# Re-slotting the attention software pipeline: longer turn and value lags, separate slot tables for the first, middle and last tile, and the second value block moved into its own tile

A Trainium2 kernel in raw Bass, reviewed for correctness before it was run.

## The reference

~~~python
import numpy as np
import jax
import jax.numpy as jnp
def _softmax(x, axis=-1):
    return jax.nn.softmax(x, axis=axis)
def _gelu(x):
    return jax.nn.gelu(x, approximate=True)
def _silu(x):
    return jax.nn.silu(x)
def _sigmoid(x):
    return jax.nn.sigmoid(x)
def _layernorm(x, axis=-1, eps=1e-05):
    m = jnp.mean(x, axis=axis, keepdims=True)
    v = jnp.var(x, axis=axis, keepdims=True)
    return (x - m) / jnp.sqrt(v + eps)
def _scatter_add(tgt, idx, src, axis=0):
    return tgt.at[idx].add(src)
def _segment_sum(src, seg, n):
    return jax.ops.segment_sum(src, seg, n)
kernel_name = 'mk_adaln_attn_ffn_d1_seqx_r2_e4ecda'
def setup_inputs(seed: int=0):
    np.random.seed(seed)
    _w = jnp.asarray
    def _rec_inputs():
        import jax
        import jax.numpy as jnp
        _rk = jax.random.key(seed)
        x = -0.000125 + 0.9999 * jax.random.normal(jax.random.fold_in(_rk, 1), (2, 2048, 512), jnp.float32)
        _lenS = 2048 - jax.random.randint(jax.random.fold_in(_rk, 7), (2,), 0, max(1, 2048 // 4) + 1, jnp.int32)
        _lenS2 = 2048 - jax.random.randint(jax.random.fold_in(_rk, 8), (2,), 0, max(1, 2048 // 4) + 1, jnp.int32)
        cond_1024 = 0.00513981 + 1.0024 * jax.random.normal(jax.random.fold_in(_rk, 11), (2, 512), jnp.float32)
        return (x, cond_1024)
    x, cond_1024 = _rec_inputs()
    def _L0_cond_setup():
        import jax, jax.numpy as jnp
        import numpy as np
        IN_FEATURES = 512
        OUT_FEATURES = 512
        BATCH = 32
        SEQ = 512
        EPS = 1e-08
        key = jax.random.key(seed)
        k1, k2, k3 = jax.random.split(key, 3)
        Efou = jax.random.normal(k1, (BATCH, SEQ, IN_FEATURES), dtype=jnp.float32)
        y = jax.random.normal(k2, (BATCH, IN_FEATURES), dtype=jnp.float32)
        weight = jax.random.normal(k3, (IN_FEATURES, OUT_FEATURES), dtype=jnp.float32)
        return {'Efou': Efou, 'y': y, 'weight': weight}
    _L0_cond_all = _L0_cond_setup()
    _L0_cond_in = {k: v for k, v in _L0_cond_all.items() if k in ('weight',)}
    del _L0_cond_all
    def _L0_attn_setup():
        import jax, jax.numpy as jnp
        import numpy as np
        D_MODEL = 512
        N_HEADS = 16
        D_HEAD = D_MODEL // N_HEADS
        WIN = 128
        NEG_INF = -1e+30
        def _band_mask(nb: int):
            ti = jnp.arange(WIN)[:, None]
            tj = jnp.arange(2 * WIN)[None, :]
            base = (tj >= ti + 1) & (tj <= ti + WIN)
            first = base & (tj >= WIN)
            rest = jnp.broadcast_to(base, (nb - 1, WIN, 2 * WIN))
            return jnp.concatenate([first[None], rest], axis=0)
        key = jax.random.key(seed)
        k1, k2, k3 = jax.random.split(key, 3)
        B, L = (4, 2048)
        x = jax.random.normal(k1, (B, L, D_MODEL), dtype=jnp.float32)
        w_qkv = jax.random.normal(k2, (D_MODEL, 3 * D_MODEL), dtype=jnp.float32) * (1.0 / np.sqrt(D_MODEL))
        w_out = jax.random.normal(k3, (D_MODEL, D_MODEL), dtype=jnp.float32) * (1.0 / np.sqrt(D_MODEL))
        return {'x': x, 'w_qkv': w_qkv, 'w_out': w_out}
    _L0_attn_all = _L0_attn_setup()
    _L0_attn_in = {k: v for k, v in _L0_attn_all.items() if k in ('w_qkv', 'w_out')}
    del _L0_attn_all
    def _L0_cond2_setup():
        import jax, jax.numpy as jnp
        import numpy as np
        N, T, D, H = (128, 256, 512, 512)
        key = jax.random.key(seed)
        k1, k2, k3, k4 = jax.random.split(key, 4)
        x = jax.random.normal(k1, (N, T, D), dtype=jnp.float32)
        h0 = jax.random.normal(k2, (N, H), dtype=jnp.float32)
        Wx = jax.random.normal(k3, (D, H), dtype=jnp.float32) / np.sqrt(D)
        Wh = jax.random.normal(k4, (H, H), dtype=jnp.float32) / np.sqrt(H)
        b = jnp.zeros((H,), dtype=jnp.float32)
        return {'x': x, 'h0': h0, 'Wx': Wx, 'Wh': Wh, 'b': b}
    _L0_cond2_all = _L0_cond2_setup()
    _L0_cond2_in = {k: v for k, v in _L0_cond2_all.items() if k in ('Wx', 'Wh', 'b')}
    del _L0_cond2_all
    def _L0_ffn_setup():
        import jax, jax.numpy as jnp
        import numpy as np
        HIDDEN = 512
        INTER = 2048
        key = jax.random.key(seed)
        k1, k2, k3, k4, k5 = jax.random.split(key, 5)
        hidden_states = jax.random.normal(k1, (4, 1024, HIDDEN), dtype=jnp.float32)
        W1 = jax.random.normal(k2, (HIDDEN, INTER), dtype=jnp.float32) * (1.0 / np.sqrt(HIDDEN))
        b1 = jax.random.normal(k3, (INTER,), dtype=jnp.float32) * 0.02
        W2 = jax.random.normal(k4, (INTER, HIDDEN), dtype=jnp.float32) * (1.0 / np.sqrt(INTER))
        b2 = jax.random.normal(k5, (HIDDEN,), dtype=jnp.float32) * 0.02
        return {'hidden_states': hidden_states, 'W1': W1, 'b1': b1, 'W2': W2, 'b2': b2}
    _L0_ffn_all = _L0_ffn_setup()
    _L0_ffn_in = {k: v for k, v in _L0_ffn_all.items() if k in ('W1', 'b1', 'W2', 'b2')}
    del _L0_ffn_all
    return {'x': x, 'cond_1024': cond_1024, 'L0_cond_weight': _L0_cond_in['weight'], 'L0_attn_w_qkv': _L0_attn_in['w_qkv'], 'L0_attn_w_out': _L0_attn_in['w_out'], 'L0_cond2_Wx': _L0_cond2_in['Wx'], 'L0_cond2_Wh': _L0_cond2_in['Wh'], 'L0_cond2_b': _L0_cond2_in['b'], 'L0_ffn_W1': _L0_ffn_in['W1'], 'L0_ffn_b1': _L0_ffn_in['b1'], 'L0_ffn_W2': _L0_ffn_in['W2'], 'L0_ffn_b2': _L0_ffn_in['b2']}
def reference(x, cond_1024, L0_cond_weight, L0_attn_w_qkv, L0_attn_w_out, L0_cond2_Wx, L0_cond2_Wh, L0_cond2_b, L0_ffn_W1, L0_ffn_b1, L0_ffn_W2, L0_ffn_b2):
    import jax
    import jax.numpy as jnp
    def _L0_cond_ref(Efou, y, weight):
        import jax, jax.numpy as jnp
        import numpy as np
        IN_FEATURES = 512
        OUT_FEATURES = 512
        BATCH = 32
        SEQ = 512
        EPS = 1e-08
        scale = 1.0 / np.sqrt(np.float32(weight.shape[0]))
        ys = y * scale
        d = jax.lax.rsqrt(jnp.einsum('bi,io->bo', ys * ys, weight * weight) + EPS)
        out = jnp.einsum('bsi,io->bso', Efou * ys[:, None, :], weight) * d[:, None, :]
        return out
    def _L0_attn_ref(x, w_qkv, w_out):
        import jax, jax.numpy as jnp
        import numpy as np
        D_MODEL = 512
        N_HEADS = 16
        D_HEAD = D_MODEL // N_HEADS
        WIN = 128
        NEG_INF = -1e+30
        def _band_mask(nb: int):
            ti = jnp.arange(WIN)[:, None]
            tj = jnp.arange(2 * WIN)[None, :]
            base = (tj >= ti + 1) & (tj <= ti + WIN)
            first = base & (tj >= WIN)
            rest = jnp.broadcast_to(base, (nb - 1, WIN, 2 * WIN))
            return jnp.concatenate([first[None], rest], axis=0)
        B, L, D = x.shape
        nb = L // WIN
        qkv = (x @ w_qkv).reshape(B, L, 3, N_HEADS, D_HEAD)
        q, k, v = (qkv[:, :, 0], qkv[:, :, 1], qkv[:, :, 2])
        def to_blocks(t):
            return t.transpose(0, 2, 1, 3).reshape(B, N_HEADS, nb, WIN, D_HEAD)
        qb, kb, vb = (to_blocks(q), to_blocks(k), to_blocks(v))
        zero_blk = jnp.zeros_like(kb[:, :, :1])
        k_kv = jnp.concatenate([jnp.concatenate([zero_blk, kb[:, :, :-1]], axis=2), kb], axis=3)
        v_kv = jnp.concatenate([jnp.concatenate([zero_blk, vb[:, :, :-1]], axis=2), vb], axis=3)
        scale = 1.0 / np.sqrt(D_HEAD)
        scores = jnp.einsum('bhnqd,bhnkd->bhnqk', qb, k_kv) * scale
        scores = jnp.where(_band_mask(nb), scores, NEG_INF)
        attn = jax.nn.softmax(scores, axis=-1)
        ob = jnp.einsum('bhnqk,bhnkd->bhnqd', attn, v_kv)
        out = ob.reshape(B, N_HEADS, L, D_HEAD).transpose(0, 2, 1, 3).reshape(B, L, D)
        return out @ w_out
    def _L0_cond2_ref(x, h0, Wx, Wh, b):
        import jax, jax.numpy as jnp
        import numpy as np
        N, T, D, H = (128, 256, 512, 512)
        xp = jnp.einsum('ntd,dh->nth', x, Wx) + b
        def step(prev_h, xp_t):
            next_h = jnp.tanh(xp_t + prev_h @ Wh)
            return (next_h, next_h)
        _, h = jax.lax.scan(step, h0, jnp.swapaxes(xp, 0, 1))
        return jnp.swapaxes(h, 0, 1)
    def _L0_ffn_ref(hidden_states, W1, b1, W2, b2):
        import jax, jax.numpy as jnp
        import numpy as np
        HIDDEN = 512
        INTER = 2048
        h = jax.nn.relu(jnp.einsum('bsh,hi->bsi', hidden_states, W1) + b1)
        return jnp.einsum('bsi,ih->bsh', h, W2) + b2
    x = x + _L0_attn_ref(_L0_cond_ref(x, cond_1024, L0_cond_weight), L0_attn_w_qkv, L0_attn_w_out)
    x = x + _L0_ffn_ref(_L0_cond2_ref(x, cond_1024, L0_cond2_Wx, L0_cond2_Wh, L0_cond2_b), L0_ffn_W1, L0_ffn_b1, L0_ffn_W2, L0_ffn_b2)
    return x
_drawn_inputs = setup_inputs
def setup_inputs(seed=0):
    import zlib
    import numpy as np
    out = dict(_drawn_inputs(seed))
    spreads = {'L0_cond2_b': (0.0, 0.1)}
    factors = {'L0_ffn_b1': 4.463, 'L0_ffn_b2': 3.248}
    for name, (base, spread) in spreads.items():
        noise = np.random.default_rng([zlib.crc32(name.encode()), seed]).standard_normal(out[name].shape)
        drawn = base * np.exp(spread * noise) if base else spread * noise
        out[name] = jnp.asarray(drawn.astype(out[name].dtype))
    for name, factor in factors.items():
        out[name] = (out[name] * factor).astype(out[name].dtype)
    return out
~~~

## The kernel before

This version passed the check below.

Parts that the change does not touch are left out, as marked.

~~~python
from contextlib import ExitStack
import concourse.bass as bass
from concourse import mybir
P = 128
F32 = mybir.dt.float32
F32R = mybir.dt.float32r
I32 = mybir.dt.int32
I8 = mybir.dt.int8
ALU = mybir.AluOpType
ACT = mybir.ActivationFunctionType
AX_X = mybir.AxisListType.X
NEG_INF = -1e30
EPS = 1e-8
STATE_TOLERANCE = 2.0 ** -17
KB = 1024
SPLIT = ("xT", "x1T", "cT", "q", "k", "oT")
SBUF_FROM, SBUF_TO = 16512, 229344
class Item:
    def __init__(self, name):
        self.name, self.use, self.split = name, None, None
        self.kind, self.w = name.rstrip("_")[:-1], int(name.rstrip("_")[-1])
class Plan:
    def __init__(self, slots, first_use, first_half, first_split, use0=0, split0=0):
        self.slots, self.items = [[Item(name) for name in names] for names in slots], {}
        self.first_use, self.first_half, self.first_split = first_use, first_half, first_split
        self.begin = first_half + use0 // 2
        self.last = False
        use, split = use0, split0
        for row in self.slots:
            for item in row:
                self.items[item.name] = item
                if item.kind != "oT":
                    item.use, use = use, use + 1
                if item.kind in SPLIT:
                    item.split, split = split, split + 1
def block_kernel(nc, x, cond, w_cond, w_qkv, w_out, w_x, w_h, b_h, w1, b1, w2, b2, out):
    B, L, D = x.shape
    DC = D // P
    HEAD = 32
    GH = P // HEAD
    WIN = P
    TT = 2 * WIN
    BLK = TT // WIN
    NT = B * L // TT
    TPB = NT // B
    RUN = 32
    COLS = B * L // RUN
    CPB = COLS // B
    CPT = TT // RUN
    MAX_SWEEPS = CPB + 1
    F = w1.shape[1]
    FC = F // P
    TS = 4
    NF = RUN // TS
    HR = 4
    assert COLS == P and D == 512 and WIN == P and TPB % 2 == 0
    SCALE = float(HEAD) ** -0.5
    COND_SCALE = float(D) ** -0.5
    UNITS = BLK * DC
    x_tiles = x.rearrange("b l d -> (b l) d").rearrange("(n q p) d -> n p q d", q=BLK, p=P)
    out_by_run = out.rearrange("b l d -> (b l) d").rearrange("(p t) d -> p t d", t=RUN)
    residual = nc.dram_tensor("residual", (B * L, D), F32, kind="Internal").ap()
    res_tiles = residual.rearrange("(n q p) d -> n p q d", q=BLK, p=P)
    res_by_run = residual.rearrange("(p t) d -> p t d", t=RUN)
    xp_dram = nc.dram_tensor("xp_dram", (NT, P, DC * TT), F32, kind="Internal").ap()
    h_dram = nc.dram_tensor("h_dram", (RUN, P, DC * COLS), F32, kind="Internal").ap()
    def put(name, shape, at, dt=F32):
        n = 4
        for d in shape[1:]:
            n *= d
        assert SBUF_FROM + at + n <= SBUF_TO, (name, at + n)
        return nc.alloc_sbuf_tensor_at(name, shape, dt, offset=SBUF_FROM + at), at + n
    def pair(name, shape, at):
        hi, at = put(name + "_hi", shape, at, F32R)
        lo, at = put(name + "_lo", shape, at, F32R)
        return (hi, lo), at
    R1, R2 = 0, 64 * KB
    w_cond_s, a = pair("w_cond", [P, DC, D], R1)
# ... lines 79 to 167 left out
    with ExitStack() as ctx:
        def sem(name):
            return ctx.enter_context(nc.semaphore(name))
        ps = ctx.enter_context(nc.psum_tensor("ps", [P, 8, 512], F32))
# ... lines 172 to 230 left out
        y_full = sem("y_full")
        y_ready = sem("y_ready")
        res_back = sem("res_back")
        res_b2 = sem("res_b2")
        y_stored = [sem("y_stored0"), sem("y_stored1")]
        SET_IDENT, SET_Q, SET_ALL = 10, 12, 14
        parts = [(stage_probs, w_cond, w_cond_s, 0), (stage_k, w_qkv, w_qkv_s, D), (stage_own, w_qkv, w_qkv_s, 0),
                 (stage_v, w_qkv, w_qkv_s, 2 * D), (stage_probs, w_out, w_out_s, 0), (stage_own, w_x, w_x_s, 0)]
        parts = [(src[:, :, :], w.rearrange("(c p) n -> p c n", p=P)[:, :, at:at + D],
                  [t[:, :, at:at + D] for t in dst]) for src, w, dst, at in parts]
        STAGED_AFTER = {4: 1, 5: 3}
        WEIGHTS = len(parts)
        LAG_T, LAG_V = 3, 4
        CREDIT = 4
        SLOTS = UNITS + LAG_V
        FL = 2
        H_AT = 12
        MID = [["x1T0", "x1T1"], ["xp0"], ["xp1"], ["xT0", "xT1"], ["cT0"], ["cT1"], ["k0"], ["k1"],
               ["oT0", "q0"], ["q1", "out0"], ["v0"], ["oT1", "v1", "out1"]]
        OWN_ONLY = ("oT", "out")
        TURNS = ("xT", "x1T")
        uses = sum(Item(n).kind != "oT" for s in MID for n in s)
        splits = sum(Item(n).kind in SPLIT for s in MID for n in s)
        before = Plan([["xT0", "xT1"], ["cT0", "cT1"], ["k0", "k1"], ["q0", "q1"], ["v0", "v1"]], 0, 0, 0)
        U0, S0 = len(before.items) - 4, 8 - 2
        assert uses % 2 == 0 and U0 % 2 == 0
        def plan_of(n, kind):
            counts = (n * uses + U0, n * (uses // 2) + U0 // 2, n * splits + S0)
            if kind == "first":
                return Plan([[] if s < 3 else MID[s] for s in range(SLOTS)], *counts, use0=4, split0=2)
            if kind == "last":
                plan = Plan([MID[s] if s < 3 else [i for i in MID[s] if Item(i).kind in OWN_ONLY] for s in range(SLOTS)]
                            + [["x1T0_", "x1T1_"], ["xp0_", "xp1_"]], *counts)
                plan.last = True
                return plan
            return Plan(MID, *counts)
        def steps_before(n, half):
            return n * 2 * UNITS + half * (DC + 1)
        def emptied(eng, plan, name):
            use = plan.items[name].use
            eng.wait_ge(work_empty[use % 2], 1 + plan.first_half + use // 2 + 1)
        def all_tiles(eng, tile):
            tile(0, 0, "first", 0)
            with eng.Fori(0, (NT - 2) // 2) as it:
                tile(it * 2 + 1, 1, "mid", it + 1)
                tile(it * 2 + 2, 0, "mid", it + 1)
            tile(NT - 1, 1, "last", NT // 2)
        def scores_of(par, u):
            all_s = score_bank[u % 2].rearrange("p b (h k) -> p (b h) k", h=2)
            first, second = all_s[:, :, 0:P], all_s[:, :, P:2 * P]
            return (all_s, second, first) if par == 0 and u < DC else (all_s, first, second)
        LAST = plan_of(NT - 1, "last")
        block = ctx.enter_context(nc.Block())
        @block.sync
        def _(sp):
# ... lines 286 to 298 left out
            def store_xp(plan, name, n):
                emptied(sp, plan, name)
                sp.dma_start(xp_dram[bass.ds(n, 1)].rearrange("n p f -> (n p) f"),
                             xp_stage[:, :, :].rearrange("p c t -> p (c t)")).then_inc(xp_out, 16)
            def tile(n, par, kind, load):
                plan = plan_of(n, kind)
                if kind == "mid":
                    store_xp(plan, "xp1", n - 1)
                emptied(sp, plan, "out1")
                sp.dma_start(res_tiles[bass.ds(n, 1)].rearrange("n p q d -> (n p) q d"), x1_nat[:, :, :])\
                    .then_inc(res_out, 16)
                if load:
                    sp.dma_start(x_nat[par][:, :, :], x_tiles[bass.ds(n + 2, 1)].rearrange("n p q d -> (n p) q d"))\
                        .then_inc(x_in[par], 16)
            tile(0, 0, "first", True)
            with sp.Fori(0, (NT - 4) // 2) as it:
                tile(it * 2 + 1, 1, "mid", True)
                tile(it * 2 + 2, 0, "mid", True)
            tile(NT - 3, 1, "mid", True)
            tile(NT - 2, 0, "mid", False)
            mid = plan_of(NT - 2, "mid")
            sp.wait_ge(work_full, mid.first_use + mid.items["v1"].use + 1)
            def load_xp(n):
                sp.dma_start(xp[:, :, n * CPT:(n + 1) * CPT, :],
                             xp_dram[n].rearrange("p (c n t) -> p c n t", c=DC, t=RUN)).then_inc(xp_in, 16)
            sp.dma_start(w_h_sb[:, :, :], w_h.rearrange("(c p) n -> p c n", p=P)).then_inc(w_h_in, 16)
            sp.wait_ge(xp_out, 16 + 16 * (NT - 2))
            for n in range(NT - 2):
                load_xp(n)
            tile(NT - 1, 1, "last", False)
            sp.wait_ge(res_out, 16 + 16 * NT)
            def load_h(n, signal):
                sp.dma_start(h_in_sb[:, :, :, :].rearrange("p t c n -> p t (c n)"),
                             h_dram[bass.ds(n * TS, TS)].rearrange("t p f -> p t f")).then_inc(signal, 16)
# ... lines 333 to 336 left out
            with sp.While(lambda: sp.snap(again)):
# ... lines 338 to 344 left out
                EARLY = 5
# ... lines 346 to 357 left out
            sp.wait_ge(scan_over, 1)
            def ffn_tile(n, first, last):
                if first:
                    sp.wait_ge(w2_lo, FC)
                sp.wait_ge(y_ready, 1 + n * TS)
# ... lines 363 to 378 left out
        def _(gp):
            nc.gpsimd.memset(ident[:, :], 0.0).then_inc(setup_gps, 1)
            nc.gpsimd.memset(own_mask[:, :], 1.0).then_inc(setup_gps, 1)
            nc.gpsimd.memset(prev_mask[:, :], 1.0).then_inc(setup_gps, 1)
            nc.gpsimd.memset(own_pred[:, :], 1).then_inc(setup_gps, 1)
            nc.gpsimd.memset(ones[:, :], 1.0).then_inc(setup_gps, 1)
            nc.gpsimd.memset(v_nat[:, 3, :], 0.0).then_inc(setup_gps, 1)
            gp.wait_ge(setup_gps, 6)
            nc.gpsimd.affine_select(out=ident[:, :], in_=ident[:, :], compare_op=ALU.not_equal, fill=1.0,
                                    base=0, pattern=[[-1, P]], channel_multiplier=1).then_inc(setup_gps, 1)
            nc.gpsimd.affine_select(out=own_mask[:, :], in_=own_mask[:, :], compare_op=ALU.is_ge, fill=0.0,
                                    base=0, pattern=[[1, P]], channel_multiplier=-1).then_inc(setup_gps, 1)
            nc.gpsimd.affine_select(out=prev_mask[:, :], in_=prev_mask[:, :], compare_op=ALU.is_ge, fill=0.0,
                                    base=-1, pattern=[[-1, P]], channel_multiplier=1).then_inc(setup_gps, 1)
            nc.gpsimd.affine_select(out=own_pred[:, :], in_=own_pred[:, :], compare_op=ALU.is_ge, fill=0,
                                    base=0, pattern=[[-1, P]], channel_multiplier=1).then_inc(setup_gps, 1)
            for t in q_one:
                nc.gpsimd.memset(t[:, :, :, :].bitcast(F32), 0.0).then_inc(setup_gps, 1)
            gp.wait_ge(w_lo, 4)
            for t in kT:
                nc.gpsimd.memset(t[:, :, 3, :].bitcast(F32), 0.0).then_inc(setup_gps, 1)
            def tile(n, par, kind, half):
                for u in range(UNITS):
                    gp.wait_ge(inv_ready, n * UNITS + u + 1)
                    nc.gpsimd.tensor_tensor(probs[u % 4][:, :, :], probs[u % 4][:, :, :],
                                            row_inv[:, u % 4, :].unsqueeze(2).to_broadcast([P, GH, P]),
                                            ALU.mult).then_inc(norm_done, 1)
            all_tiles(gp, tile)
            emptied(gp, LAST, "xp1_")
            gp.wait_ge(res_out, 16 + 16 * NT)
            gp.wait_ge(xp_out, 16 + 16 * (NT - 2))
            gp.dma_start(b2_rows[:, :], b2.rearrange("(a n) -> a n", a=1).to_broadcast([P, D])).then_inc(b2_in, 16)
            for k in range(2):
# ... lines 412 to 433 left out
        def _(act):
            for b in range(B):
                act.dma_start(cond_T[:, :, b], cond[b].rearrange("(c p) -> p c", p=P),
                              allow_slow_non_contiguous=True).then_inc(cond_in, 16)
            act.dma_start(bh_T[:, :], b_h.rearrange("(c p) -> p c", p=P), allow_slow_non_contiguous=True).then_inc(biases_in, 16)
            act.dma_start(b1_T[:, :], b1.rearrange("(c p) -> p c", p=P), allow_slow_non_contiguous=True).then_inc(biases_in, 16)
            act.nop().then_inc(exp_done, CREDIT)
            act.nop().then_inc(h_done, DC)
# ... lines 442 to 448 left out
            def full(plan, item):
                act.wait_ge(work_full, plan.first_use + item.use + 1)
            def emit(plan, item, n, par):
                name, w = item.kind, item.w
                if name == "oT":
                    act.wait_ge(pv_done, CREDIT + n * UNITS + (w + 1) * DC)
                    nc.scalar.activation(oT[0][:, :, :], o_bank, ACT.Copy).then_inc(split_hi, 1)
                    return
                if name == "out":
# ... lines 458 to 470 left out
                elif name == "x1T":
                    nc.scalar.activation(xT[0][:, 2 * w:2 * w + 2, :], bank.rearrange("p (c t) -> p c t", c=2),
                                         ACT.Copy).then_inc(split_hi, 1)
                elif name == "q":
                    for r in range(GH):
                        rows = slice(r * HEAD, (r + 1) * HEAD)
                        last = nc.scalar.activation(q_one[0][rows, r, 2 * w:2 * w + 2, :],
                                                    bank[rows, :].rearrange("p (g t) -> p g t", g=2), ACT.Copy)
                    last.then_inc(split_hi, 1)
                elif name == "k":
                    nc.scalar.activation(kT[0][:, 2 * w:2 * w + 2, 2 * par:2 * par + 2, :],
                                         bank.rearrange("p (g s t) -> p g s t", g=2, s=2), ACT.Copy)\
                        .then_inc(split_hi, 1)
                elif name == "v":
                    nc.scalar.activation(v_nat[:, 2 * par + w, :], bank, ACT.Copy).then_inc(work_empty[item.use % 2], 1)
                elif name == "xp":
                    if w == 0 and not plan.last:
                        act.wait_ge(xp_out, 16 * n)
                    for j in range(2):
                        c = 2 * w + j
                        if plan.last:
                            k = NT - 1 if item.name[-1] == "_" else NT - 2
                            dst = xp[:, c, k * CPT:(k + 1) * CPT, :].rearrange("p n t -> p (n t)")
                        else:
                            dst = xp_stage[:, c, :]
                        last = nc.scalar.activation(dst, bank[:, j * TT:(j + 1) * TT], ACT.Identity,
                                                    bias=bh_T[:, c:c + 1])
                    last.then_inc(work_empty[item.use % 2], 1)
            act.wait_ge(now_set, 1)
            act.wait_ge(biases_in, 32)
            for i, row in enumerate(before.slots):
                if i == 2:
                    for part in (1, 2, 3):
                        w_part(part)
                    act.wait_ge(w_lo, 4)
                if i == 3:
                    act.wait_ge(setup_gps, SET_Q)
                for item in row:
                    emit(before, item, 0, 0)
            w_part(4)
            w_part(5)
            act.wait_ge(setup_gps, SET_ALL)
            def tile(n, par, kind, half):
                plan = plan_of(n, kind)
                for s in range(len(plan.slots)):
                    row = plan.slots[s]
                    if s == 3 and kind != "last":
                        act.wait_ge(now_set, n + 2)
                    if row and row[0].name[:2] == "oT":
                        emit(plan, row[0], n, par)
                        row = row[1:]
                    for item in row:
                        if item.kind in TURNS:
                            emit(plan, item, n, 1 - par)
                    if s < UNITS:
                        U = n * UNITS + s
                        act.wait_ge(max_ready, U + 1)
                        act.wait_ge(turn_done, CREDIT + U + 1 - 4)
                        for r in range(GH):
                            last = nc.scalar.activation(
                                probs[s % 4][:, r, :], scores_of(par, s)[1][:, r, :], ACT.Exp,
                                bias=neg_max[:, s % 4, r:r + 1], scale=SCALE, accum_out=row_sum[:, s % 4, r:r + 1])
                        last.then_inc(exp_done, 1)
                    for item in row:
                        if item.kind in TURNS:
                            continue
                        emit(plan, item, n, 1 - par)
            all_tiles(act, tile)
            act.wait_ge(flag_ready, 1)
            sweep, again = act.alloc_register("act_sweep"), act.alloc_register("act_again")
            act.reg_mov(sweep, 0)
            act.reg_mov(again, 1)
            with act.While(lambda: act.snap(again)):
                s = act.snap(sweep, min_val=0, max_val=MAX_SWEEPS)
                with act.Fori(0, RUN // HR) as tr:
                    for j in range(HR):
                        G = s * RUN + tr * HR + j
                        act.wait_ge(h_out[j], 16 + (s * (RUN // HR) + tr) * 16)
                        for m in range(DC):
# ... lines 550 to 554 left out
            act.wait_ge(scan_over, 1)
            def h_part(n, par, first=False):
                if not first:
                    act.wait_ge(h_in, n * 16)
                nc.scalar.activation(h_s[par][0][:, :, :, :].rearrange("p t c n -> p (t c n)"),
                                     h_in_sb[:, :, :, :].rearrange("p t c n -> p (t c n)"), ACT.Copy).then_inc(h_hi, 1)
            def ffn_tile(n, par, first, last):
                for m in range(FC):
                    if first and m < FC // 2:
                        if m == 0:
                            act.wait_ge(w2_in, 16 * FC)
# ... lines 566 to 569 left out
                    nc.scalar.activation(hid_tmp[m % 2][:, :], ps[:, m % 4, :], ACT.Relu, bias=b1_T[:, m:m + 1])\
                        .then_inc(relu_done, 1)
                    if m == H_AT and not last:
                        if first:
                            act.wait_ge(w2_lo, FC)
                        h_part(n + 1, 1 - par)
            h_part(0, 0, True)
            ffn_tile(0, 0, True, False)
            with act.Fori(0, (NF - 2) // 2) as it:
                ffn_tile(it * 2 + 1, 1, False, False)
# ... lines 580 to 582 left out
        def _(dve):
# ... lines 584 to 623 left out
            def lo_part(plan, item, n, par):
                name, w = item.kind, item.w
                if name == "out":
                    dve.wait_ge(work_full, plan.first_use + item.use + 1)
                    if w == 0:
                        dve.wait_ge(res_out, 16 + n * 16)
                    nc.vector.tensor_tensor(x1_nat[:, w, :], work_bank[item.use % 2], x_nat[par][:, w, :], ALU.add)\
                        .then_inc(work_empty[item.use % 2], 1)
                    return
                if item.split is None:
                    return
                dve.wait_ge(split_hi, plan.first_split + item.split + 1)
                if name == "oT":
                    nc.vector.tensor_tensor(oT[1][:, :, :], o_bank, oT[0][:, :, :].bitcast(F32), ALU.subtract)\
# ... lines 638 to 654 left out
                else:
                    dst, factor = (xT, ys_now) if name == "xT" else (cT, demod_now)
                    for j in range(2):
                        c = 2 * w + j
                        last = nc.vector.scalar_tensor_tensor(
                            out=dst[1][:, c, :], in0=bank[:, j * TT:(j + 1) * TT], scalar=factor[:, c:c + 1],
                            in1=dst[0][:, c, :].bitcast(F32), op0=ALU.mult, op1=ALU.subtract)
                last.then_inc(work_empty[item.use % 2], 1)
            for i, row in enumerate(before.slots):
                if i == 2:
                    for part in (1, 2, 3):
                        w_rest(part)
                if i == 3:
                    dve.wait_ge(setup_gps, SET_Q)
                for item in row:
                    lo_part(before, item, 0, 0)
            w_rest(4)
            w_rest(5)
            dve.wait_ge(setup_gps, SET_ALL)
            def tile(n, par, kind, half):
                plan = plan_of(n, kind)
                count = [0]
                def own(ins):
# ... lines 678 to 682 left out
                def max_of(u):
                    dve.wait_ge(scores_done, n * UNITS + u + 1)
                    _, prev, own_s = scores_of(par, u)
                    if par == 0 and u < DC:
                        own(nc.vector.tensor_scalar(prev, prev, before_now[:, 0:1], None, ALU.add))
                    dve.sem_inc(select_gate, 1)
# ... lines 689 to 692 left out
                def invert(u):
                    dve.wait_ge(exp_done, CREDIT + n * UNITS + u + 1)
                    nc.vector.reciprocal(row_inv[:, u % 4, :], row_sum[:, u % 4, :]).then_inc(inv_ready, 1)
                def mask(u):
                    dve.wait_ge(turn_done, CREDIT + n * UNITS + u + 1)
                    dve.wait_ge(pv_done, CREDIT + n * UNITS + u - 1)
                    nc.vector.tensor_tensor(own_T[u % 2][:, :, :], turn_bank,
                                            own_mask[:, :].unsqueeze(1).to_broadcast([P, GH, P]), ALU.mult)
                    nc.vector.tensor_tensor(prev_T[u % 2][:, :, :], turn_bank,
                                            prev_mask[:, :].unsqueeze(1).to_broadcast([P, GH, P]), ALU.mult)\
                        .then_inc(masked, 1)
                for s in range(len(plan.slots)):
                    row = plan.slots[s]
                    if s == 3 and kind != "last":
                        nc.vector.tensor_copy(ys_now[:, :], ys_tile[:, bass.ds(n + 1, 1), :].rearrange("p b c -> p (b c)"))
                        nc.vector.tensor_copy(demod_now[:, :], demod_tile[:, bass.ds(n + 1, 1), :].rearrange("p b c -> p (b c)"))\
                            .then_inc(now_set, 1)
                        dve.wait_ge(now_set, n + 2)
                    if row and row[0].name[:2] == "oT":
                        lo_part(plan, row[0], n, par)
                        row = row[1:]
                    if s < UNITS:
                        max_of(s)
                    for item in row:
                        if item.kind in TURNS:
                            lo_part(plan, item, n, 1 - par)
                    if 0 <= s - 1 < UNITS:
                        invert(s - 1)
                    if 0 <= s - LAG_T < UNITS:
                        mask(s - LAG_T)
                    for item in row:
                        if item.kind not in TURNS:
                            lo_part(plan, item, n, par if item.kind == "out" else 1 - par)
            all_tiles(dve, tile)
            emptied(dve, LAST, "xp1_")
            dve.wait_ge(res_out, 16 + 16 * NT)
            dve.wait_ge(xp_out, 16 + 16 * (NT - 2))
            then(nc.vector.memset(starts[:, :, :], 0.0))
            for b in range(B):
                last = nc.vector.tensor_copy(starts[:, :, b * CPB:b * CPB + 1], cond_T[:, :, b:b + 1])
            then(last)
            nc.vector.tensor_copy(states[:, HR - 1, :, :], starts[:, :, :]).then_inc(flag_ready, 1)
            dve.wait_ge(xp_in, 16 * (NT - 2))
            sweep, again = dve.alloc_register("dve_sweep"), dve.alloc_register("dve_again")
            dve.reg_mov(sweep, 0)
            dve.reg_mov(again, 1)
            with dve.While(lambda: dve.snap(again)):
                s = dve.snap(sweep, min_val=0, max_val=MAX_SWEEPS)
                with dve.Fori(0, RUN // HR) as tr:
                    for j in range(HR):
                        G = s * RUN + tr * HR + j
# ... lines 744 to 749 left out
                STEPS = B + 4
# ... lines 751 to 803 left out
            with dve.Fori(0, (NF - 2) // 2) as it:
                ffn_tile(it * 2 + 1, 1, False)
                ffn_tile(it * 2 + 2, 0, False)
            ffn_tile(NF - 1, 1, True)
        @block.tensor
        def _(pe):
            for j in range(2):
                pe.nop().then_inc(work_empty[j], 1)
            pe.nop().then_inc(turn_done, CREDIT)
            pe.nop().then_inc(pv_done, CREDIT)
# ... lines 814 to 822 left out
            pe.wait_ge(setup_dve, 3)
            pe.wait_ge(setup_gps, SET_IDENT)
            def three(dst, a, b, first, last):
                nc.tensor.matmul(dst, a[0], b[0], start=first, stop=False)
                nc.tensor.matmul(dst, a[0], b[1], start=False, stop=False)
                return nc.tensor.matmul(dst, a[1], b[0], start=False, stop=last)
            def turn(bank, src, w):
                for j in range(2):
                    for q in range(BLK):
                        c = 2 * w + j
                        last = nc.tensor.transpose(bank[:, j * TT + q * P:j * TT + (q + 1) * P],
                                                   src[:, q, c * P:(c + 1) * P], ident[:, :])
                return last
            def product(bank, weight, col, src, w):
                for j in range(2):
                    c = col + (2 * w + j) * P
                    for k in range(DC):
                        last = three(bank[:, j * TT:(j + 1) * TT], [p[:, k, c:c + P] for p in weight],
                                     [p[:, k, :] for p in src], k == 0, k == DC - 1)
                return last
            def rows(bank, src, q, weight, col):
                for k in range(DC):
                    last = three(bank, [p[:, k, q * P:(q + 1) * P] for p in src],
                                 [p[:, k, col:col + D] for p in weight], k == 0, k == DC - 1)
                return last
            def emit(plan, item, par, half):
                name, w, bank = item.kind, item.w, work_bank[item.use % 2]
                pe.wait_ge(work_empty[item.use % 2], 1 + plan.first_half + item.use // 2)
                if name == "xT":
                    if w == 0:
                        pe.wait_ge(x_in[par], 16 * (half + 1))
                    last = turn(bank, x_nat[par], w)
                elif name == "cT":
                    if w == 0:
                        emptied(pe, plan, "xT1")
                    last = product(bank, w_cond_s, 0, xT, w)
                elif name == "q":
                    last = product(bank, w_qkv_s, 0, cT, w)
                elif name == "k":
                    if w == 0:
                        emptied(pe, plan, "cT1")
                    last = product(bank, w_qkv_s, D, cT, w)
                elif name == "v":
                    last = rows(bank, cT, w, w_qkv_s, 2 * D)
                elif name == "out":
                    last = rows(bank, oT, 0, w_out_s, 0)
                elif name == "x1T":
                    if w == 0 and item.name == "x1T0_":
                        emptied(pe, plan, "out1")
                    elif w == 0:
                        pe.wait_ge(work_empty[1], 1 + plan.begin)
                    last = turn(bank, x1_nat, w)
                elif name == "xp":
                    if w == 0:
                        emptied(pe, plan, item.name.replace("xp0", "x1T1"))
                    last = product(bank, w_x_s, 0, xT, w)
                last.then_inc(work_full, 1)
            for row in before.slots:
                for item in row:
                    if item.name == "cT0":
                        pe.wait_ge(w_lo, 1)
                    if item.name in ("k0", "q0", "v0"):
                        pe.wait_ge(w_lo, 2 + ("k0", "q0", "v0").index(item.name))
                    emit(before, item, 0, 0)
            def tile(n, par, kind, half):
                plan = plan_of(n, kind)
                def scores(u):
                    q, g = divmod(u, DC)
                    slot = 2 * par + q
                    if u == 0:
                        pe.wait_ge(work_empty[0], 1 + plan.begin)
                        if kind == "first":
                            pe.wait_ge(setup_gps, SET_ALL)
                    pe.wait_ge(exp_done, CREDIT + n * UNITS + u - 1)
                    both = slice(0, 4, 3) if slot == 0 else slice(slot - 1, slot + 1)
                    for r in range(GH):
                        last = three(scores_of(par, u)[0][:, r, :].rearrange("p (s k) -> p s k", s=2),
                                     [t[:, r, g, q * P:(q + 1) * P] for t in q_one], [t[:, g, both, :] for t in kT],
                                     True, True)
                    last.then_inc(scores_done, 1)
                def turn_probs(u):
                    pe.wait_ge(norm_done, n * UNITS + u + 1)
                    pe.wait_ge(masked, 1 + n * UNITS + u)
                    for r in range(GH):
                        last = nc.tensor.transpose(turn_bank[:, r, :], probs[u % 4][:, r, :], ident[:, :])
                    last.then_inc(turn_done, 1)
                def probs_v(u):
                    q, g = divmod(u, DC)
                    slot = 2 * par + q
                    if u == 0:
                        pe.wait_ge(work_empty[1], 1 + plan.begin)
                    pe.wait_ge(masked, 1 + n * UNITS + u + 1)
                    if g == 0:
                        pe.wait_ge(o_ready, 1 + n * BLK + q)
                    for probs_T, s, first in ((prev_T, (slot - 1) % 4, True), (own_T, slot, False)):
                        for r in range(GH):
                            cols = slice(g * P + r * HEAD, g * P + (r + 1) * HEAD)
                            last = nc.tensor.matmul(o_bank[r * HEAD:(r + 1) * HEAD, g, :], v_nat[:, s, cols],
                                                    probs_T[u % 2][:, r, :], start=first, stop=not first,
                                                    tile_position=(0, r * HEAD))
                    last.then_inc(pv_done, 1)
                for s in range(len(plan.slots)):
                    if s < UNITS:
                        scores(s)
                    for item in plan.slots[s]:
                        if item.kind in TURNS:
                            emit(plan, item, 1 - par, half)
                    if 0 <= s - LAG_T < UNITS:
                        turn_probs(s - LAG_T)
                    late = s - LAG_V == DC
                    if 0 <= s - LAG_V < UNITS and not late:
                        probs_v(s - LAG_V)
                    for item in plan.slots[s]:
                        if item.kind == "oT" or item.kind in TURNS:
                            continue
                        if item.kind == "out":
                            pe.wait_ge(o_ready, 1 + n * BLK + item.w + 1)
                            if kind == "first":
                                pe.wait_ge(w_lo, WEIGHTS)
                        emit(plan, item, 1 - par, half)
                    if late:
                        probs_v(s - LAG_V)
            all_tiles(pe, tile)
            pe.wait_ge(w_h_in, 16)
            pe.wait_ge(flag_ready, 1)
            sweep, again = pe.alloc_register("pe_sweep"), pe.alloc_register("pe_again")
            pe.reg_mov(sweep, 0)
            pe.reg_mov(again, 1)
            order = [(m, k) for m in (0, 1) for k in range(DC - 1)] + [(0, DC - 1), (1, DC - 1)] + \
                    [(m, k) for m in range(2, DC) for k in range(DC)]
            with pe.While(lambda: pe.snap(again)):
                s = pe.snap(sweep, min_val=0, max_val=MAX_SWEEPS)
                with pe.Fori(0, RUN // HR) as tr:
                    for j in range(HR):
                        G = s * RUN + tr * HR + j
# ... lines 958 to 966 left out
                pe.wait_ge(off_ready, s + 1)
                nc.tensor.matmul(ps[0:1, 0, 0:1], off[:, :], ones[:, :], start=True, stop=True).then_inc(count_ready, 1)
                pe.wait_ge(flag_ready, s + 2)
                pe.reg_add(sweep, sweep, 1)
                pe.reg_load(again, sweep_on[0:1, 0:1])
            pe.wait_ge(w1_lo, DC)
            def ffn_tile(n, par, first):
                for i in range(FC + FL):
                    if i < FC:
# ... lines 976 to 1005 left out
_INS = ["x", "cond_1024", "L0_cond_weight", "L0_attn_w_qkv", "L0_attn_w_out", "L0_cond2_Wx", "L0_cond2_Wh",
        "L0_cond2_b", "L0_ffn_W1", "L0_ffn_b1", "L0_ffn_W2", "L0_ffn_b2"]
def kernel(**inputs):
# ... lines 1009 to 1014 left out
    for name in _INS:
        a = _np.ascontiguousarray(inputs[name])
        arrays[f"in_{name}_dram"] = a
        args.append(nc.dram_tensor(f"in_{name}_dram", a.shape, _mybir.dt.from_np(a.dtype), kind="ExternalInput").ap())
    out = nc.dram_tensor("out_dram", inputs["x"].shape, _mybir.dt.float32, kind="ExternalOutput").ap()
# ... lines 1020 to 1023 left out
~~~

## The change

The change lengthens the lags between scores, probability transposes and the value product (`LAG_T, LAG_V = 4, 5`), so the tensor engine waits less on the softmax chain. Each kind of tile gets its own slot table (`FIRST`, `MID`, `ENDING`). The second value block of a tile is deferred to the start of that tile as `v1_`, and both output projections go in the final slot of the first and middle tiles, so one of them can fill the gap while the last attention block is split. Use and split counters are now derived from the plans, and waits already implied by the work-bank handshake are dropped.

~~~diff
--- before.py
+++ after.py
@@ -19,21 +19,21 @@
     def __init__(self, name):
         self.name, self.use, self.split = name, None, None
         self.kind, self.w = name.rstrip("_")[:-1], int(name.rstrip("_")[-1])
 class Plan:
-    def __init__(self, slots, first_use, first_half, first_split, use0=0, split0=0):
+    def __init__(self, slots, rounds, round_splits, use0, split0):
         self.slots, self.items = [[Item(name) for name in names] for names in slots], {}
-        self.first_use, self.first_half, self.first_split = first_use, first_half, first_split
-        self.begin = first_half + use0 // 2
+        self.first_use, self.rounds, self.first_split, self.use0 = 2 * rounds, rounds, round_splits, use0
         self.last = False
         use, split = use0, split0
-        for row in self.slots:
+        for s, row in enumerate(self.slots):
             for item in row:
-                self.items[item.name] = item
+                self.items[item.name], item.slot = item, s
                 if item.kind != "oT":
                     item.use, use = use, use + 1
                 if item.kind in SPLIT:
                     item.split, split = split, split + 1
+        self.uses, self.splits = use - use0, split - split0
 def block_kernel(nc, x, cond, w_cond, w_qkv, w_out, w_x, w_h, b_h, w1, b1, w2, b2, out):
     B, L, D = x.shape
     DC = D // P
     HEAD = 32
@@ -239,37 +239,41 @@
         parts = [(src[:, :, :], w.rearrange("(c p) n -> p c n", p=P)[:, :, at:at + D],
                   [t[:, :, at:at + D] for t in dst]) for src, w, dst, at in parts]
         STAGED_AFTER = {4: 1, 5: 3}
         WEIGHTS = len(parts)
-        LAG_T, LAG_V = 3, 4
+        LAG_T, LAG_V = 4, 5
         CREDIT = 4
         SLOTS = UNITS + LAG_V
         FL = 2
         H_AT = 12
-        MID = [["x1T0", "x1T1"], ["xp0"], ["xp1"], ["xT0", "xT1"], ["cT0"], ["cT1"], ["k0"], ["k1"],
-               ["oT0", "q0"], ["q1", "out0"], ["v0"], ["oT1", "v1", "out1"]]
-        OWN_ONLY = ("oT", "out")
+        MID = [["v1_", "x1T0", "x1T1"], [], ["xp0"], ["xp1"], ["xT0", "xT1"], ["cT0"], ["cT1"], ["k0"],
+               ["oT0", "k1"], ["q0"], ["q1"], ["v0"], ["oT1", "out0", "out1"]]
+        FIRST = [["xT0", "xT1"], ["cT0"], ["cT1"], [], ["k0"], ["k1"], [], [],
+                 ["oT0", "q0"], ["q1"], ["v0"], [], ["oT1", "out0", "out1"]]
+        ENDING = [["v1_", "x1T0", "x1T1"], [], ["xp0"], [], [], ["xp1"], [], [],
+                  ["oT0"], ["out0"], [], [], ["oT1", "out1"], ["x1T0_", "x1T1_"], ["xp0_", "xp1_"]]
+        BEFORE = [["xT0", "xT1"], ["cT0", "cT1"], ["k0", "k1"], ["q0", "q1"], ["v0", "v1"]]
         TURNS = ("xT", "x1T")
-        uses = sum(Item(n).kind != "oT" for s in MID for n in s)
-        splits = sum(Item(n).kind in SPLIT for s in MID for n in s)
-        before = Plan([["xT0", "xT1"], ["cT0", "cT1"], ["k0", "k1"], ["q0", "q1"], ["v0", "v1"]], 0, 0, 0)
-        U0, S0 = len(before.items) - 4, 8 - 2
-        assert uses % 2 == 0 and U0 % 2 == 0
+        before = Plan(BEFORE, 0, 0, 0, 0)
+        first = Plan(FIRST, 0, 0, before.uses, before.splits)
+        mid = Plan(MID, 0, 0, 0, 0)
+        USE0 = before.uses + first.uses - mid.uses
+        SPLIT0 = before.splits + first.splits - mid.splits
+        assert mid.uses % 2 == 0 and len(MID) == len(FIRST) == SLOTS
         def plan_of(n, kind):
-            counts = (n * uses + U0, n * (uses // 2) + U0 // 2, n * splits + S0)
             if kind == "first":
-                return Plan([[] if s < 3 else MID[s] for s in range(SLOTS)], *counts, use0=4, split0=2)
-            if kind == "last":
-                plan = Plan([MID[s] if s < 3 else [i for i in MID[s] if Item(i).kind in OWN_ONLY] for s in range(SLOTS)]
-                            + [["x1T0_", "x1T1_"], ["xp0_", "xp1_"]], *counts)
-                plan.last = True
-                return plan
-            return Plan(MID, *counts)
+                return first
+            plan = Plan(ENDING if kind == "last" else MID, n * (mid.uses // 2), n * mid.splits, USE0, SPLIT0)
+            plan.last = kind == "last"
+            return plan
         def steps_before(n, half):
             return n * 2 * UNITS + half * (DC + 1)
         def emptied(eng, plan, name):
             use = plan.items[name].use
-            eng.wait_ge(work_empty[use % 2], 1 + plan.first_half + use // 2 + 1)
+            eng.wait_ge(work_empty[use % 2], 1 + plan.rounds + use // 2 + 1)
+        def last_emptied(eng, plan):
+            use = plan.use0 - 1
+            eng.wait_ge(work_empty[use % 2], 1 + plan.rounds + use // 2 + 1)
         def all_tiles(eng, tile):
             tile(0, 0, "first", 0)
             with eng.Fori(0, (NT - 2) // 2) as it:
                 tile(it * 2 + 1, 1, "mid", it + 1)
@@ -315,10 +319,9 @@
                 tile(it * 2 + 1, 1, "mid", True)
                 tile(it * 2 + 2, 0, "mid", True)
             tile(NT - 3, 1, "mid", True)
             tile(NT - 2, 0, "mid", False)
-            mid = plan_of(NT - 2, "mid")
-            sp.wait_ge(work_full, mid.first_use + mid.items["v1"].use + 1)
+            sp.wait_ge(work_full, LAST.first_use + LAST.items["v1_"].use + 1)
             def load_xp(n):
                 sp.dma_start(xp[:, :, n * CPT:(n + 1) * CPT, :],
                              xp_dram[n].rearrange("p (c n t) -> p c n t", c=DC, t=RUN)).then_inc(xp_in, 16)
             sp.dma_start(w_h_sb[:, :, :], w_h.rearrange("(c p) n -> p c n", p=P)).then_inc(w_h_in, 16)
@@ -513,16 +516,18 @@
             def tile(n, par, kind, half):
                 plan = plan_of(n, kind)
                 for s in range(len(plan.slots)):
                     row = plan.slots[s]
-                    if s == 3 and kind != "last":
+                    if kind != "last" and s == plan.items["xT0"].slot:
                         act.wait_ge(now_set, n + 2)
                     if row and row[0].name[:2] == "oT":
                         emit(plan, row[0], n, par)
                         row = row[1:]
-                    for item in row:
-                        if item.kind in TURNS:
-                            emit(plan, item, n, 1 - par)
+                    if s > 0 or kind == "first":
+                        for item in row:
+                            if item.kind in TURNS:
+                                emit(plan, item, n, 1 - par)
+                        row = [item for item in row if item.kind not in TURNS]
                     if s < UNITS:
                         U = n * UNITS + s
                         act.wait_ge(max_ready, U + 1)
                         act.wait_ge(turn_done, CREDIT + U + 1 - 4)
@@ -531,11 +536,9 @@
                                 probs[s % 4][:, r, :], scores_of(par, s)[1][:, r, :], ACT.Exp,
                                 bias=neg_max[:, s % 4, r:r + 1], scale=SCALE, accum_out=row_sum[:, s % 4, r:r + 1])
                         last.then_inc(exp_done, 1)
                     for item in row:
-                        if item.kind in TURNS:
-                            continue
-                        emit(plan, item, n, 1 - par)
+                        emit(plan, item, n, par if item.name == "v1_" else 1 - par)
             all_tiles(act, tile)
             act.wait_ge(flag_ready, 1)
             sweep, again = act.alloc_register("act_sweep"), act.alloc_register("act_again")
             act.reg_mov(sweep, 0)
@@ -702,9 +705,9 @@
                                             prev_mask[:, :].unsqueeze(1).to_broadcast([P, GH, P]), ALU.mult)\
                         .then_inc(masked, 1)
                 for s in range(len(plan.slots)):
                     row = plan.slots[s]
-                    if s == 3 and kind != "last":
+                    if kind != "last" and s == plan.items["xT0"].slot:
                         nc.vector.tensor_copy(ys_now[:, :], ys_tile[:, bass.ds(n + 1, 1), :].rearrange("p b c -> p (b c)"))
                         nc.vector.tensor_copy(demod_now[:, :], demod_tile[:, bass.ds(n + 1, 1), :].rearrange("p b c -> p (b c)"))\
                             .then_inc(now_set, 1)
                         dve.wait_ge(now_set, n + 2)
@@ -846,9 +849,9 @@
                                  [p[:, k, col:col + D] for p in weight], k == 0, k == DC - 1)
                 return last
             def emit(plan, item, par, half):
                 name, w, bank = item.kind, item.w, work_bank[item.use % 2]
-                pe.wait_ge(work_empty[item.use % 2], 1 + plan.first_half + item.use // 2)
+                pe.wait_ge(work_empty[item.use % 2], 1 + plan.rounds + item.use // 2)
                 if name == "xT":
                     if w == 0:
                         pe.wait_ge(x_in[par], 16 * (half + 1))
                     last = turn(bank, x_nat[par], w)
@@ -869,9 +872,9 @@
                 elif name == "x1T":
                     if w == 0 and item.name == "x1T0_":
                         emptied(pe, plan, "out1")
                     elif w == 0:
-                        pe.wait_ge(work_empty[1], 1 + plan.begin)
+                        last_emptied(pe, plan)
                     last = turn(bank, x1_nat, w)
                 elif name == "xp":
                     if w == 0:
                         emptied(pe, plan, item.name.replace("xp0", "x1T1"))
@@ -888,12 +891,10 @@
                 plan = plan_of(n, kind)
                 def scores(u):
                     q, g = divmod(u, DC)
                     slot = 2 * par + q
-                    if u == 0:
-                        pe.wait_ge(work_empty[0], 1 + plan.begin)
-                        if kind == "first":
-                            pe.wait_ge(setup_gps, SET_ALL)
+                    if u == 0 and kind == "first":
+                        pe.wait_ge(setup_gps, SET_ALL)
                     pe.wait_ge(exp_done, CREDIT + n * UNITS + u - 1)
                     both = slice(0, 4, 3) if slot == 0 else slice(slot - 1, slot + 1)
                     for r in range(GH):
                         last = three(scores_of(par, u)[0][:, r, :].rearrange("p (s k) -> p s k", s=2),
@@ -908,10 +909,12 @@
                     last.then_inc(turn_done, 1)
                 def probs_v(u):
                     q, g = divmod(u, DC)
                     slot = 2 * par + q
-                    if u == 0:
-                        pe.wait_ge(work_empty[1], 1 + plan.begin)
+                    if u == 0 and kind == "first":
+                        last_emptied(pe, plan)
+                    elif u == 0:
+                        emptied(pe, plan, "v1_")
                     pe.wait_ge(masked, 1 + n * UNITS + u + 1)
                     if g == 0:
                         pe.wait_ge(o_ready, 1 + n * BLK + q)
                     for probs_T, s, first in ((prev_T, (slot - 1) % 4, True), (own_T, slot, False)):
@@ -920,29 +923,26 @@
                             last = nc.tensor.matmul(o_bank[r * HEAD:(r + 1) * HEAD, g, :], v_nat[:, s, cols],
                                                     probs_T[u % 2][:, r, :], start=first, stop=not first,
                                                     tile_position=(0, r * HEAD))
                     last.then_inc(pv_done, 1)
-                for s in range(len(plan.slots)):
+                for s, row in enumerate(plan.slots):
                     if s < UNITS:
                         scores(s)
-                    for item in plan.slots[s]:
-                        if item.kind in TURNS:
+                    for item in row:
+                        if item.kind in TURNS or item.name == "v1_":
                             emit(plan, item, 1 - par, half)
                     if 0 <= s - LAG_T < UNITS:
                         turn_probs(s - LAG_T)
-                    late = s - LAG_V == DC
-                    if 0 <= s - LAG_V < UNITS and not late:
+                    if 0 <= s - LAG_V < UNITS:
                         probs_v(s - LAG_V)
-                    for item in plan.slots[s]:
-                        if item.kind == "oT" or item.kind in TURNS:
+                    for item in row:
+                        if item.kind == "oT" or item.kind in TURNS or item.name == "v1_":
                             continue
                         if item.kind == "out":
                             pe.wait_ge(o_ready, 1 + n * BLK + item.w + 1)
                             if kind == "first":
                                 pe.wait_ge(w_lo, WEIGHTS)
                         emit(plan, item, 1 - par, half)
-                    if late:
-                        probs_v(s - LAG_V)
             all_tiles(pe, tile)
             pe.wait_ge(w_h_in, 16)
             pe.wait_ge(flag_ready, 1)
             sweep, again = pe.alloc_register("pe_sweep"), pe.alloc_register("pe_again")
~~~

## The check

The check is the build for the chip, then a run in the instruction-level simulator with its race detector on. The run must end, and the outputs must be finite and agree with the reference within bounds. The ways it can end:

A. it passes
B. a data race: two accesses to the same memory (SBUF, PSUM or DRAM) that nothing orders, a PSUM bank conflict among them
C. a semaphore race: a wait that different increments can meet, or an increment or clear that is not ordered with a wait and can change what the wait sees
D. deadlock or hang: instructions wait on each other for ever, whether the build finds the cycle, the simulator stops, or the run times out
E. NaN or inf turns up in an output or on the way
F. wrong values: finite, but they differ from the reference by more than the check allows
G. a read of memory that was never written or still holds another tile's data, or an access out of bounds
H. the build refuses the kernel: no space, an operand or instruction that the hardware rules do not allow, or a check of the builder such as low-precision accumulation
I. the chip stops the program with an error

## The review, before the run

**Counters.** `before` has 10 uses and 8 splits, `FIRST` 11 and 10, `MID` 16 and 12. So `USE0` = 5 and `SPLIT0` = 6. Tile 1 then starts at use 16+5 = 21 = 10+11 and split 12+6 = 18 = 8+10, which is correct. Adding the even `2 * rounds` keeps bank parity. The wait `1 + plan.rounds + item.use // 2` counts every earlier use of that bank. `last_emptied` names use 9 for the first tile (`v1`) and use 4 afterwards (the previous `out1`), both right.

**Dropped wait in `scores(0)`.** q and k must be fully split. In `FIRST` and `MID`, `v0` (use 18) waits for `q0` (16), and `out0` (19) waits for `q1` (17). k0 and k1 are older in the same banks. In `before`, `v0` and `v1` do the same. Safe.

**`v1_`.** ACT writes `v_nat[:, 2 * par + w, :]` with the tile's own `par`. The old contents of that slot were last read by the previous tile's units 0–3, which precede the `v1_` matmul on PE. cT is overwritten only from slot 5. `probs_v(0)` waits on `emptied(pe, plan, "v1_")`, and v0 is covered by `out1`'s bank wait. SP's wait before reloading weight space moved to `LAST.items["v1_"]`, which is still after the last use of cT. Safe.

**xT, x1T, cT, kT, q.** The cT, k and xp products wait for their source's second half by name and for its first half through their bank; the q and v products follow `k0`'s wait in PE order. Overwrites follow the readers in PE order. In `FIRST`, k0 at slot 4 writes kT slots 2–3 after scores 0–3 have read zero slot 3. Safe.

**Rings.** `exp(s)` needs the turn of s−4, which PE issues in slot s after `scores(s)` and any TURNS item. From slot 4 on, those items do not wait on `exp(s)`. ACT takes `v1_` and x1T after `exp(0)`. `mask(u)` waits for `pv_done` of u−2. No cycle found. `ys_now` is rewritten only after DVE has waited on the splits of its last ACT readers.

**oT: least trust.** oT is one hi/lo pair, not two buffers. ACT writes all of it with `nc.scalar.activation(oT[0][:, :, :], o_bank, ACT.Copy)`. DVE writes all of `oT[1]`. Both output projections read the same columns through `rows(bank, oT, 0, w_out_s, 0)`.

In the old table `out0` stood in slot 9 and `oT1` in slot 11. PE therefore finished reading oT for `out0` before it issued unit 7's `probs_v`, and ACT's wait on `pv_done` protected the buffer implicitly. `ENDING` keeps that order (`out0` slot 9, `oT1` slot 12).

`FIRST` and `MID` now end in `["oT1", "out0", "out1"]`. In slot 12, with n = 0:
- PE issues `probs_v(7)`, raising `pv_done` to 4+8 = 12.
- PE then emits `out0`. It waits for `o_ready` ≥ 1+0+0+1 = 2, which `oT0` already supplied in slot 8. The q1 bank wait is also met, so twelve matmuls start reading oT hi and lo.
- ACT's `oT1` waits only for `pv_done` ≥ `CREDIT + n * UNITS + (w + 1) * DC` = 12, then overwrites `oT[0]`. DVE follows on `oT[1]` after `split_hi`.

ACT and DVE never wait for `out0`'s `work_full` before writing, and PE's `o_ready` wait concerns only the first block. The overwrite by `oT1` and the reads by `out0` start from the same event and overlap. The Trainium architecture page says engines run in parallel and are ordered only by semaphores; none stands here. `out0` could also mix block 0 with block 1, giving wrong rows, but the unordered access comes first, in tile 0.

`out1` is properly held by `o_ready` ≥ 3.

**Build and numerics.** Shapes, dtypes, allocations and matmul flags are unchanged. `plan.items["xT0"]` is not looked up for the last tile.

Chances: A 5%, B 84%, C 2%, D 3%, E 0.5%, F 4%, G 0.5%, H 0.5%, I 0.5%

Forecast: B

## The result

The version failed with a data race.

~~~text
RaceCondition: Single-core race (core 0)
WRITE(oT_hi_81) without proper synchronization with prior op READ(oT_hi_81) which is PE instruction #550, but this WRITE is only synchronized with PE instructions through #548.
Prior Instruction I-4059 :  PE Matmult out=[dt.float32@ps_set+512:[[4096, 128], [1, 512]]] in=[dt.float32r@w_out_lo_54_set:[[2048, 128], [1, 512]], dt.float32r@oT_hi_81_set:[[512, 128], [1, 128]]] start_tensor_calc=False stop_tensor_calc=False tile_size=(128, 128) tile_position=(0, 0) 
Current Instruction I-934 : ACT Activation wait:S[pv_done]>=12 out=[dt.float32r@oT_hi_81_set:[[512, 128], [1, 512]]] in=[dt.float32@ps_set+3584:[[4096, 128], [1, 512]], 0, 1, 0] func=ActivationFunctionType.Copy  update:S[split_hi]++1
~~~

## The repair

A later version passed the same check. Against the failing version:

~~~diff
--- before.py
+++ after.py
@@ -240,21 +240,21 @@
                   [t[:, :, at:at + D] for t in dst]) for src, w, dst, at in parts]
         STAGED_AFTER = {4: 1, 5: 3}
         WEIGHTS = len(parts)
         LAG_T, LAG_V = 4, 5
         CREDIT = 4
         SLOTS = UNITS + LAG_V
         FL = 2
         H_AT = 12
         MID = [["v1_", "x1T0", "x1T1"], [], ["xp0"], ["xp1"], ["xT0", "xT1"], ["cT0"], ["cT1"], ["k0"],
-               ["oT0", "k1"], ["q0"], ["q1"], ["v0"], ["oT1", "out0", "out1"]]
+               ["oT0", "k1"], ["q0"], ["q1"], ["out0"], ["oT1", "v0", "out1"]]
         FIRST = [["xT0", "xT1"], ["cT0"], ["cT1"], [], ["k0"], ["k1"], [], [],
-                 ["oT0", "q0"], ["q1"], ["v0"], [], ["oT1", "out0", "out1"]]
+                 ["oT0", "q0"], ["q1"], [], ["out0"], ["oT1", "v0", "out1"]]
         ENDING = [["v1_", "x1T0", "x1T1"], [], ["xp0"], [], [], ["xp1"], [], [],
                   ["oT0"], ["out0"], [], [], ["oT1", "out1"], ["x1T0_", "x1T1_"], ["xp0_", "xp1_"]]
         BEFORE = [["xT0", "xT1"], ["cT0", "cT1"], ["k0", "k1"], ["q0", "q1"], ["v0", "v1"]]
         TURNS = ("xT", "x1T")
         before = Plan(BEFORE, 0, 0, 0, 0)
         first = Plan(FIRST, 0, 0, before.uses, before.splits)
         mid = Plan(MID, 0, 0, 0, 0)
         USE0 = before.uses + first.uses - mid.uses
         SPLIT0 = before.splits + first.splits - mid.splits
~~~

## Why

**The fault.** `oT` is one hi/lo pair that holds the attention output of block 0 and then of block 1 of a tile. For each block ACT rewrites all of the hi half with `nc.scalar.activation(oT[0][:, :, :], o_bank, ACT.Copy)`. Its only guard is `act.wait_ge(pv_done, CREDIT + n * UNITS + (w + 1) * DC)`. That wait says unit `(w + 1) * DC - 1` has been accumulated. It says something about `out0`'s reads of `oT` only if PE issues `out0` before that unit's `probs_v`.

Before the change that order held. `MID` had `out0` in slot 9, and unit 7 came in slot 11 (7 + `LAG_V` 4). The change sets `LAG_V` to 5, so unit 7 comes in slot 12, and `FIRST` and `MID` now end in `["oT1", "out0", "out1"]`. In slot 12 PE runs `probs_v(s - LAG_V)` first and then the row's items, so `out0` follows unit 7.

**The message by numbers.**
- `wait:S[pv_done]>=12` is `CREDIT` 4 + 0·8 + 2·4, so n = 0 and w = 1. This is `oT1` of the first tile.
- The PE read takes `w_out_lo` with `oT_hi` and has both start and stop false. Inside `three` that is the second matmul, `nc.tensor.matmul(dst, a[0], b[1], start=False, stop=False)`.
- `before` uses numbers 0–9. In `FIRST`, `v0` is 18, `out0` is 19 and `out1` is 20, so `out0` takes `work_bank[1]`. The output at `ps_set+512` fits bank 1, though the definition of `work_bank` is left out.

`probs_v(7)` raises `pv_done` to 12 and releases ACT. PE goes straight on to `out0`, whose `o_ready` wait asks for 2, the count that `oT0` accounts for. The reads for `out0` and the overwrite for `oT1` then follow the same event with nothing between them. DVE's write of `oT[1]` hangs on ACT's `split_hi`, so by the code it is no better ordered; the run stopped before reporting it. `MID` ends with the same row, so by the code every middle tile has the same race; no run shows that.

**The repair.** The lines that cure it put `out0` in slot 11 in both `FIRST` and `MID`. There PE issues `probs_v(6)`, then `out0`, and only in slot 12 `probs_v(7)`. The TensorE page states that matmuls start and end in program order, so `pv_done` = 12 now implies that `out0` has read `oT`. This is real ordering through the existing semaphore and does not merely silence the check. `ENDING` had `out0` in slot 9 already and is not touched.

Moving `v0` to slot 12 is not what removes the race. `v0` reads `cT` and writes `v_nat`, so it can stand between `oT1` and `out1`, giving PE work that does not need `oT` while the split runs. The swap gives `out0` number 18 and `v0` number 19. The totals of uses and splits are unchanged, so `USE0`, `SPLIT0` and the bank parity of the other items stay as they were. Moving only `out0` to slot 11 should also cure the race (not run). So should an added ACT wait on `out0`'s `work_full` before the `oT1` copy (not run).

**Not settled.** The message does not print what PE instructions #548 and #549 are. #548 as the end of `probs_v(7)` fits the order but is not shown. How many output rows would have been wrong is not shown either.

## On a chip

It could do harm on a chip, depending on timing: ACT can overwrite `oT` with block 1 while PE is still reading block 0 for `out0`, giving finite but wrong rows in `x1_nat` with no semaphore to prevent it. This rests on the code's waits and on the Trainium architecture overview, which says that engines run in parallel and that unsynchronised access to the same memory is a real hazard. No chip run is shown.

## The review in hindsight

The review named the fault and the letter. The deciding step was to take `oT` as a single buffer and ask what held `oT1`'s overwrite behind `out0`'s reads. It found that the old protection was implicit in PE order, then put in numbers: ACT "waits only for `pv_done` ≥ `CREDIT + n * UNITS + (w + 1) * DC` = 12". The tool printed that same wait, on the same tensor.

It also compared the three tables separately and saw that `ENDING` keeps the safe order. The repair confirms this by leaving that table alone.

One step was left unsaid. The claim that the old order protected the buffer needs matmuls to complete in program order, because after its initial credit `pv_done` is raised only by the last matmul of each `probs_v`. The review speaks of PE having "finished reading" before issuing, without giving that ground. The conclusion is unaffected.

## What to carry to other kernels

When a software pipeline is re-slotted, list for each single-buffered tensor the event that releases its next writer, and check that every reader is still ordered to complete before that event. A wait on one product's semaphore does not cover another reader unless something orders that reader's completion before the increment. Here that was PE program order with matmuls that complete in order, so moving `out0` past the increment removed the protection without changing any wait. Check each slot table separately, since one table can keep the order while another loses it.
